# A change to a kernel

A Trainium2 kernel in Tile for eight cores. Each change is traced through the code before it is run; then its result is given, and at the end why.

## The inputs

From the reference program:

~~~python
kernel_name = 'mk_sandwich_d1_jaxref_r8_531cce'
~~~

The reference program's inputs, by name, type and shape, before any split over the cores:

~~~text
L0_attn_x: bfloat16 [4, 1024, 128]
L0_attn_wq: bfloat16 [128, 32]
L0_attn_bq: bfloat16 [32]
L0_attn_wqc: bfloat16 [32, 0]
L0_attn_bqc: bfloat16 [0]
L0_attn_wqr: bfloat16 [128, 128]
L0_attn_bqr: bfloat16 [128]
L0_attn_wkv: bfloat16 [128, 32]
L0_attn_bkv: bfloat16 [32]
L0_attn_wkr: bfloat16 [128, 128]
L0_attn_bkr: bfloat16 [128]
L0_attn_wkc: bfloat16 [32, 0]
L0_attn_bkc: bfloat16 [0]
L0_attn_wv: bfloat16 [32, 128]
L0_attn_bv: bfloat16 [128]
L0_attn_wo: bfloat16 [128, 128]
L0_attn_bo: bfloat16 [128]
L0_ffn_ln_scale: bfloat16 [128]
L0_ffn_ln_bias: bfloat16 [128]
L0_ffn_gate_w: bfloat16 [8, 128]
L0_ffn_Wg: bfloat16 [8, 128, 256]
L0_ffn_Wu: bfloat16 [8, 128, 256]
L0_ffn_Wd: bfloat16 [8, 256, 128]
L0_ffn_sWg: bfloat16 [128, 256]
L0_ffn_sWu: bfloat16 [128, 256]
L0_ffn_sWd: bfloat16 [256, 128]
~~~

## The kernel

This version passes the check below.

~~~python
import math
import numpy as np
import ml_dtypes
import concourse.bass as bass
import concourse.tile as tile
from concourse import mybir
F32 = mybir.dt.float32
BF16 = mybir.dt.bfloat16
ACT = mybir.ActivationFunctionType
ALU = mybir.AluOpType
NE = 8
SCALE = 1.0 / math.sqrt(8.0)
def input_shard_spec():
    return {"L0_attn_x": (("core_a", "core_b"), None, None)}
def _tables():
    inv = 1.0 / 10000.0 ** (np.arange(0, 128, 2, dtype=np.float32) / 128)
    ang = np.arange(1024, dtype=np.float32)[:, None] * inv[None, :]
    emb = np.concatenate([ang, ang], axis=-1)
    cos = np.cos(emb).T.astype(np.float32)
    sin = np.sin(emb).T.astype(np.float32)
    sin[:64] *= -1.0
    cs = np.stack([cos, sin], axis=1)
    own = cs.reshape(128, 2, 4, 128, 2)
    csk = cs.reshape(128, 2, 4, 256)
    csm = np.stack([np.concatenate([csk, own[..., h]], axis=3).transpose(0, 2, 1, 3)
                    for h in range(2)])
    i = np.arange(128)[:, None] % 64
    k = np.arange(128)[None, :]
    ml = np.stack([np.where((k - h + 1) // 2 - 1 == i, -30000.0, 0.0) for h in range(2)])
    mr = (i >= np.arange(64)[None, :]).astype(np.float32)
    dm = np.concatenate([ml, np.stack([mr, mr])], axis=2)
    bf = ml_dtypes.bfloat16
    return csm.astype(bf), dm.astype(bf)
def kernel(tc, ins, outs):
    nc = tc.nc
    out = outs[0]
    g = {k: ins["L0_" + k] for k in (
        "attn_x", "attn_wqr", "attn_bqr", "attn_wkv", "attn_bkv", "attn_wkr", "attn_bkr",
        "attn_wv", "attn_bv", "attn_wo", "attn_bo", "ffn_ln_scale", "ffn_ln_bias",
        "ffn_gate_w", "ffn_Wg", "ffn_Wu", "ffn_Wd", "ffn_sWg", "ffn_sWu", "ffn_sWd")}
    x = g["attn_x"]
    csm_np, dm_np = _tables()
    csm_d = nc.inline_tensor(csm_np, name="csm_tab")
    dm_d = nc.inline_tensor(dm_np, name="dm_tab")
    idb_d = nc.inline_tensor(np.eye(128).astype(ml_dtypes.bfloat16), name="idb_tab")
    idf_d = nc.inline_tensor(np.eye(128).astype(np.float32), name="idf_tab")
    pm = np.zeros((128, 8), np.float32)
    for p in range(128):
        pm[p, (p // 8) % 8] = 1.0
    pm_d = nc.inline_tensor(np.repeat(pm[:, :, None], 128, axis=2).astype(ml_dtypes.bfloat16), name="pm_tab")
    half = nc.sync.partition_id() % 2
    half_pe = nc.tensor.partition_id() % 2
    from contextlib import ExitStack
    with ExitStack() as es:
        cst = es.enter_context(tc.sbuf_pool(name="cst", bufs=1))
        wrk = es.enter_context(tc.sbuf_pool(name="wrk", bufs=2))
        hpool = es.enter_context(tc.sbuf_pool(name="hp", bufs=4))
        ppool = es.enter_context(tc.sbuf_pool(name="pp", bufs=8))
        big = es.enter_context(tc.psum_pool(name="big", bufs=2))
        accp = es.enter_context(tc.psum_pool(name="accp", bufs=1))
        gup = es.enter_context(tc.psum_pool(name="gup", bufs=2))
        sml = es.enter_context(tc.psum_pool(name="sml", bufs=1))
        def T(shape, dt, name):
            return cst.tile(shape, dt, name=name)
        xk = T([128, 8, 128], BF16, "xk")
        xr = x[0].rearrange("(j p) e -> p j e", p=128)
        idb = T([128, 128], BF16, "idb")
        wk = T([128, 192], BF16, "wk")
        wq = T([128, 192], BF16, "wq")
        csm = T([128, 4, 2, 384], BF16, "csm")
        brow = T([128, 4, 192], BF16, "brow")
        oneb = T([128, 256], BF16, "oneb")
        rowb = T([10, 128], BF16, "rowb")
        wkv = T([128, 128], BF16, "wkv")
        wv = T([128, 128], BF16, "wv")
        xo = T([128, 4, 128], BF16, "xo")
        dm = T([128, 192], BF16, "dm")
        pmk = T([128, 8, 128], BF16, "pmk")
        idf = T([128, 128], F32, "idf")
        wob = T([128, 128], BF16, "wob")
        bo1 = T([1, 128], BF16, "bo1")
        vz = T([128, 8, 4, 160], BF16, "vz")
        epsc = T([128, 1], F32, "epsc")
        dum = T([128, 1], F32, "dum")
        EN = mybir.EngineType
        ends = {}
        def later(inst, eng):
            tc.add_manual_dep(inst.ins, ends[eng].ins.name, NOSYNC, reason="after the head")
            return inst
        NOSYNC = mybir.DependencyInfo(mybir.DependencyClass.NoSync, mybir.DependencyReason.DATA)
        with tc.manual_schedule(engines={EN.DVE, EN.PE, EN.Activation, EN.Pool}):
            nc.vector.memset(epsc[:], 1e-5)
            nc.vector.memset(oneb[:], 1.0)
            nc.gpsimd.memset(brow[:].bitcast(F32), 0.0)
            nc.gpsimd.memset(wkv[:], 0.0)
            nc.gpsimd.memset(wv[:], 0.0)
            dps = sml.tile([128, 512], F32, name="dps", tag="sml")
            nc.tensor.matmul(dps[:, 0:128], lhsT=oneb[:, 0:128], rhs=oneb[:].rearrange("p (a w) -> p a w", a=2)[:, bass.ds(half_pe, 1), :], start=True, stop=True)
            for n in range(22):
                nc.tensor.matmul(dps[:, 0:256], lhsT=oneb[:, 0:128], rhs=oneb[:], start=True, stop=True)
            for j in range(8):
                nc.vector.memset(vz[:, j].bitcast(F32), 0.0)
            mhalf = T([128, 8], F32, "mhalf")
            nc.gpsimd.memset(mhalf[:], -0.5)
            nc.sync.dma_start(out=xk[:, 0:2, :], in_=xr[:, 0:2, :])
            nc.scalar.activation(dum[:], epsc[:], ACT.Gelu)
            nc.sync.dma_start(out=xk[:, 2:4, :], in_=xr[:, 2:4, :])
            nc.sync.dma_start(out=wk[:, 0:128], in_=g["attn_wkr"][:, :])
            nc.gpsimd.dma_start(out=brow[0:1, 0, 0:128], in_=g["attn_bkr"][:].unsqueeze(0))
            nc.gpsimd.dma_start(out=brow[0:1, 1, 0:128], in_=g["attn_bqr"][:].unsqueeze(0))
            nc.sync.dma_start(out=wq[:, 0:128], in_=g["attn_wqr"][:, :])
            nc.scalar.dma_start(out=xk[:, 4:8, :], in_=xr[:, 4:8, :])
            nc.scalar.dma_start(out=idb[:], in_=idb_d[:, :])
            nc.gpsimd.dma_start(out=brow[0:1, 2, 0:32], in_=g["attn_bkv"][:].unsqueeze(0))
            nc.gpsimd.dma_start(out=brow[0:1, 3, 0:128], in_=g["attn_bv"][:].unsqueeze(0))
            nc.sync.dma_start(out=csm[:, 0], in_=csm_d[bass.ds(half, 1), :, 0].squeeze(0))
            nc.scalar.dma_start(out=wkv[:, 0:32], in_=g["attn_wkv"][:, :])
            nc.sync.dma_start(out=csm[:, 1], in_=csm_d[bass.ds(half, 1), :, 1].squeeze(0))
            nc.sync.dma_start(out=wv[0:32, :], in_=g["attn_wv"][:, :])
            nc.sync.dma_start(out=pmk[:], in_=pm_d[:, :, :])
            nc.sync.dma_start(out=csm[:, 2:4], in_=csm_d[bass.ds(half, 1), :, 2:4].squeeze(0))
            nc.sync.dma_start(out=dm[:], in_=dm_d[bass.ds(half, 1), :, :].squeeze(0))
            nc.sync.dma_start(out=wob[:], in_=g["attn_wo"][:, :])
            nc.sync.dma_start(out=bo1[:], in_=g["attn_bo"][:].unsqueeze(0))
            nc.sync.dma_start(out=rowb[0:8, :], in_=g["ffn_gate_w"][:, :])
            nc.sync.dma_start(out=rowb[8:9, :], in_=g["ffn_ln_scale"][:].unsqueeze(0))
            nc.sync.dma_start(out=rowb[9:10, :], in_=g["ffn_ln_bias"][:].unsqueeze(0))
            nc.sync.dma_start(out=xo[:], in_=x[0].rearrange("(c p h) e -> h p c e", p=128, h=2)[bass.ds(half, 1)].squeeze(0))
            nc.sync.dma_start(out=idf[:], in_=idf_d[:, :])
            WG = T([128, 9, 256], BF16, "WG")
            WU = T([128, 9, 256], BF16, "WU")
            WD = T([128, 9, 2, 128], BF16, "WD")
            nc.sync.dma_start(out=WG[:, 8, :], in_=g["ffn_sWg"][:, :])
            nc.sync.dma_start(out=WU[:, 8, :], in_=g["ffn_sWu"][:, :])
            nc.sync.dma_start(out=WD[:, 8], in_=g["ffn_sWd"][:, :].rearrange("(i p) d -> p i d", p=128))
            nc.sync.dma_start(out=WG[:, 0:8, :], in_=g["ffn_Wg"].rearrange("n e i -> e n i"))
            nc.sync.dma_start(out=WU[:, 0:8, :], in_=g["ffn_Wu"].rearrange("n e i -> e n i"))
            for i in range(2):
                nc.sync.dma_start(out=WD[:, 0:8, i, :], in_=g["ffn_Wd"][:, 128 * i:128 * i + 128, :].rearrange("n p d -> p n d"))
            st = T([128, 8, 6], F32, "st")
            mv = T([128, 8, 2], F32, "mv")
            rs = T([128, 8], F32, "rs")
            sd = T([128, 8], F32, "sd")
            xn = T([128, 8, 128], BF16, "xn")
            xnT = T([128, 8, 128], BF16, "xnT")
            xnv = xnT[:].rearrange("p j (r h) -> p j h r", h=2)
            kq = T([128, 4, 384], BF16, "kq")
            qz = T([128, 8, 512], BF16, "qz")
            ckv = T([128, 1024], BF16, "ckv")
            gelus = []
            slow = [False]
            kqm = T([128, 3, 384], BF16, "kqm")
            kqx = T([128, 3], F32, "kqx")
            hb = T([128, 16], BF16, "hb")
            gflag = T([1, 1], mybir.dt.int32, "gflag")
            def bound():
                later(nc.vector.tensor_tensor(kqm[:, 0:2], kq[:, 0:2, :], kq[:, 2:4, :], ALU.max), "DVE")
                nc.vector.tensor_tensor(kqm[:, 2], kqm[:, 0], kqm[:, 1], ALU.max)
                nc.vector.reduce_max(kqx[:], kqm[:, 2].rearrange("p (n w) -> p n w", w=128), axis=mybir.AxisListType.X)
                later(nc.gpsimd.memset(hb[:], 0.0), "Pool")
                for i in range(2):
                    later(nc.gpsimd.tensor_copy(hb[64 * i:64 * i + 64, 8 * i:8 * i + 8], pmk[64 * i:64 * i + 64, :, 0]), "Pool")
                nc.vector.tensor_scalar(kqx[:], kqx[:], 1.0e15, 0.25, ALU.min, ALU.max)
                nc.gpsimd.tensor_tensor(yb[0][:, 128:130], kqx[:, 0:2], kqx[:, 2:3].to_broadcast([128, 2]), ALU.mult)
            def verdict():
                bd = sml.tile([16, 16], F32, name="bd", tag="sml")
                nc.tensor.matmul(bd[:], lhsT=hb[:], rhs=ev[0][:, :, 128:130], start=True, stop=True)
                over = wrk.tile([16, 16], F32, name="over")
                cnt = wrk.tile([16, 1], F32, name="cnt")
                nc.vector.tensor_scalar(over[:], bd[:], 60.0 * math.sqrt(8.0), None, ALU.is_gt)
                nc.vector.reduce_sum(cnt[:], over[:], axis=mybir.AxisListType.X)
                yield
                tot = sml.tile([1, 1], F32, name="tot", tag="sml")
                nc.tensor.matmul(tot[:], lhsT=cnt[:], rhs=ones[0:16, 0:1], start=True, stop=True)
                nc.vector.tensor_copy(gflag[:], tot[:])
                yield
            def st_stats(s):
                for j in (2 * s, 2 * s + 1):
                    nc.vector.bn_stats(st[:, j, :], xk[:, j, :])
                for j in (2 * s, 2 * s + 1):
                    nc.vector.bn_aggr(mv[:, j, :], st[:, j, :])
                sl = slice(2 * s, 2 * s + 2)
                nc.vector.tensor_scalar(sd[:, sl], mv[:, sl, 1], 1e-5, None, ALU.add)
                ends["Pool"] = nc.gpsimd.tensor_tensor(rs[:, sl], sd[:, sl], mhalf[:, 0:2], ALU.pow)
            tps = {}
            def st_norm(s):
                sl = slice(2 * s, 2 * s + 2)
                pool_, tag_ = ((gup, "gu"), (gup, "gu"), (accp, "acc"), (sml, "sml"))[s]
                tp = tps[s] = pool_.tile([128, 2, 128], BF16, name="tp", tag=tag_)
                for i in range(2):
                    j = 2 * s + i
                    nc.vector.tensor_scalar(xn[:, j, :], xk[:, j, :], mv[:, j, 0:1], rs[:, j:j + 1], ALU.subtract, ALU.mult)
                    nc.tensor.transpose(tp[:, i, :], xn[:, j, :], idb[:])
            Ms, bbs, vvs, ts = {}, {}, {}, {}
            def st_xnT(s):
                nc.scalar.copy(xnT[:, 2 * s:2 * s + 2, :], tps[s][:])
            def st_mm(s):
                bb = bbs[s] = gup.tile([128, 512], F32, name="bb", tag="gu")
                M = Ms[s] = big.tile([128, 2, 512], F32, name="M", tag="big")
                for i in (1, 0):
                    for (w_, n, c0, wd, rhs) in ((wk, 0, 0, 256, xnT[:, 2 * s:2 * s + 2, :]),
                                                 (wq, 1, 256, 128, xnv[:, 2 * s:2 * s + 2, bass.ds(half_pe, 1), :])):
                        o = bb[:, c0:c0 + wd] if i else M[:, 0, c0:c0 + wd]
                        nc.tensor.matmul(o, lhsT=w_[:, 64 * i:64 * i + 128], rhs=rhs, start=True, stop=False)
                        nc.tensor.matmul(o, lhsT=brow[:, n, 64 * i:64 * i + 128], rhs=oneb[:, 0:wd], start=False, stop=True)
                nc.tensor.matmul(M[:, 1, 0:256], lhsT=wkv[:], rhs=xnT[:, 2 * s:2 * s + 2, :], start=True, stop=False)
                nc.tensor.matmul(M[:, 1, 0:256], lhsT=brow[:, 2, 0:128], rhs=oneb[:], start=False, stop=True)
            def st_bt(s):
                bt = hpool.tile([128, 384], BF16, name="bt")
                t1 = hpool.tile([128, 384], BF16, name="t1")
                t2 = hpool.tile([128, 384], BF16, name="t2")
                ts[s] = t1, t2
                nc.scalar.copy(bt[:], bbs[s][:, 0:384])
                ts[s] += (bt,)
                if s < 3:
                    ends["Pool"] = nc.gpsimd.tensor_tensor(t2[:], bt[:], csm[:, s, 1, :], ALU.mult)
            def st_t1(s):
                nc.vector.tensor_tensor(ts[s][0][:], Ms[s][:, 0, 0:384], csm[:, s, 0, :], ALU.mult)
            def st_add(s):
                if s == 3:
                    nc.vector.tensor_tensor(ts[s][1][:], ts[s][2][:], csm[:, s, 1, :], ALU.mult)
                nc.vector.tensor_add(ts[s][0][:], ts[s][0][:], ts[s][1][:])
            def st_kq(s):
                gelus.append(nc.scalar.activation(kq[:, s, :], ts[s][0][:], ACT.Gelu))
            def st_ckv(s):
                gelus.append(nc.scalar.activation(ckv[:, 256 * s:256 * s + 256], Ms[s][:, 1, 0:256], ACT.Gelu))
            def st_qz(s):
                nc.vector.tensor_tensor(qz[:, :, 128 * s:128 * s + 128], kq[:, s, 256:384].unsqueeze(1).to_broadcast([128, 8, 128]), pmk[:], ALU.mult)
            def st_v(s):
                if s % 2 == 0:
                    pool_, tag_ = ((accp, "acc"), (sml, "sml"))[s // 2]
                    vvs[s] = pool_.tile([128, 2, 2, 128], F32, name="vv", tag=tag_)
                    vvs[s + 1] = vvs[s]
                for i in range(2):
                    j = 2 * s + i
                    ends["PE"] = nc.tensor.matmul(vvs[s][:, s % 2, i, :], lhsT=ckv[:, 128 * j:128 * j + 128], rhs=wv[:], start=True, stop=True)
            def st_vz(s):
                for i in range(2):
                    j = 2 * s + i
                    ends["DVE"] = nc.vector.tensor_copy(vz[:, j].rearrange("p r (m w) -> p r m w", w=40)[:, :, :, 0:8],
                                          vvs[s][:, s % 2, i, :].rearrange("p (r m d) -> p r m d", r=4, m=4))
            def fill(n, pool_=sml, tag_="sml"):
                d = pool_.tile([128, 512], F32, name="dps", tag=tag_)
                for _ in range(n):
                    nc.tensor.matmul(d[:, 0:256], lhsT=oneb[:, 0:128], rhs=oneb[:], start=True, stop=True)
            st_stats(0)
            nc.gpsimd.tensor_copy(wk[:, 128:192], wk[:, 0:64])
            nc.gpsimd.tensor_copy(brow[0:1, 0:2, 128:192], brow[0:1, 0:2, 0:64])
            st_stats(1)
            nc.gpsimd.tensor_copy(wq[:, 128:192], wq[:, 0:64])
            st_norm(0)
            st_xnT(0)
            fill(2)
            st_stats(2)
            st_norm(1)
            st_xnT(1)
            st_mm(0)
            st_stats(3)
            st_norm(2)
            st_bt(0)
            st_xnT(2)
            st_mm(1)
            st_norm(3)
            st_t1(0)
            st_bt(1)
            st_ckv(0)
            st_xnT(3)
            st_mm(2)
            st_t1(1)
            st_add(0)
            st_bt(2)
            st_kq(0)
            fill(4, accp, "acc")
            st_ckv(1)
            st_mm(3)
            st_t1(2)
            st_add(1)
            st_bt(3)
            st_kq(1)
            st_ckv(2)
            st_v(0)
            fill(4)
            st_t1(3)
            st_add(2)
            st_qz(0)
            st_kq(2)
            st_ckv(3)
            st_v(1)
            st_add(3)
            st_kq(3)
            st_v(2)
            st_v(3)
            fill(4, gup, "gu")
            st_vz(0)
            st_qz(1)
            st_vz(1)
            st_qz(2)
            st_qz(3)
            st_vz(2)
            st_vz(3)
        em = T([128, 4, 32], BF16, "em")
        ones = T([128, 128], F32, "ones")
        ebase = T([128, 16], F32, "ebase")
        gco = T([128, 8], F32, "gco")
        mr8 = T([128, 4, 8], F32, "mr8")
        later(nc.gpsimd.memset(em[:], 0.0), "Pool")
        for m in range(4):
            later(nc.gpsimd.memset(em[:, m, 8 * m:8 * m + 8], 1.0), "Pool")
        later(nc.gpsimd.memset(ones[:], 1.0), "Pool")
        later(nc.gpsimd.memset(ebase[:], math.e), "Pool")
        later(nc.gpsimd.memset(mr8[:], 3.0e38), "Pool")
        later(nc.gpsimd.memset(gco[:, 0:2], 1.0 + 1e-5), "Pool")
        later(nc.gpsimd.memset(gco[:, 2:8], 1e-5), "Pool")
        wst = T([128, 6], F32, "wst")
        wmv = T([128, 2], F32, "wmv")
        wo32 = T([128, 128], F32, "wo32")
        bo32 = T([1, 128], F32, "bo32")
        colb = T([128, 10], F32, "colb")
        gws = T([128, 8], F32, "gws")
        gwl = T([128, 8], F32, "gwl")
        gcb = T([128, 8], F32, "gcb")
        bst = T([1, 6], F32, "bst")
        bob = T([128, 128], F32, "bob")
        bmv = T([1, 2], F32, "bmv")
        bvc = T([128, 1], F32, "bvc")
        def consts():
            later(nc.vector.bn_stats(wst[:], wob[:]), "DVE")
            nc.vector.bn_aggr(wmv[:], wst[:])
            nc.vector.tensor_scalar(wo32[:], wob[:], wmv[:, 0:1], None, ALU.subtract)
            later(nc.vector.bn_stats(bst[:], bo1[:]), "DVE")
            nc.vector.bn_aggr(bmv[:], bst[:])
            nc.vector.tensor_scalar(bo32[:], bo1[:], bmv[:, 0:1], None, ALU.subtract)
            cb_ps = sml.tile([128, 10], BF16, name="cb_ps", tag="sml")
            pe(nc.tensor.transpose(cb_ps[:], rowb[:], idb[0:10, 0:10]))
            nc.vector.tensor_copy(colb[:], cb_ps[:])
            yield
            bc_ps = sml.tile([128, 1], F32, name="bc_ps", tag="sml")
            pe(nc.tensor.matmul(bc_ps[:], lhsT=brow[:, 3, 0:128], rhs=oneb[:, 0:1], start=True, stop=True))
            nc.vector.tensor_copy(bvc[:], bc_ps[:])
            yield
            bw_ps = sml.tile([1, 128], F32, name="bw_ps", tag="sml")
            pe(nc.tensor.matmul(bw_ps[:], lhsT=bvc[:], rhs=wo32[:], start=True, stop=True))
            nc.vector.tensor_add(bo32[:], bo32[:], bw_ps[:])
            yield
            bb_ps = sml.tile([128, 128], F32, name="bb_ps", tag="sml")
            pe(nc.tensor.matmul(bb_ps[:], lhsT=ones[0:1, :], rhs=bo32[:], start=True, stop=True))
            nc.vector.tensor_copy(bob[:], bb_ps[:])
            nc.vector.tensor_scalar(gws[:], colb[:, 0:8], colb[:, 8:9], None, ALU.mult)
            nc.vector.tensor_scalar(gwl[:], colb[:, 0:8], colb[:, 9:10], None, ALU.mult)
            gc_ps = sml.tile([128, 8], F32, name="gc_ps", tag="sml")
            yield
            pe(nc.tensor.matmul(gc_ps[:], lhsT=ones[:], rhs=gwl[:], start=True, stop=True))
            nc.vector.tensor_copy(gcb[:], gc_ps[:])
            yield
            bound()
        yb = [T([128, 130 if c == 0 else 128], BF16, f"yb{c}") for c in range(4)]
        ev = [T([128, 8, 130 if c == 0 else 128], BF16, f"ev{c}") for c in range(4)]
        ysl = T([128, 4, 128], BF16, "ysl")
        evs = T([128, 8, 512], BF16, "evs")
        ccs = ExitStack()
        es.callback(ccs.close)
        cc = ccs.enter_context(tc.collective(replica_groups=[list(range(8))], shared_outs=[e_[:] for e_ in ev], sems=4))
        ov = out.rearrange("b (c p h) e -> c p b h e", p=128, h=2)
        def share(c):
            inc = cc.remote_dma_broadcast_einops(ev[c][:], yb[c][:], remote_sem=cc.sems[c], repeat="R p f -> S p R f")
            cc.wait_inc(cc.sems[c], inc, acquire=[ev[c][:]])
            if c < 3:
                stores(c, ev[c][:, :, 0:128])
        def stores(c, src):
            sv = src.rearrange("p (b h) e -> p b h e", h=2)
            if c == 0 or slow[0] and c < 3:
                for h in range(2):
                    (nc.gpsimd if slow[0] else nc.sync).dma_start(out=ov[c, :, :, h], in_=sv[:, :, h])
            else:
                nc.sync.dma_start(out=ov[c], in_=sv)
        def groups_of(c):
            per_m = [[(m, j, 2 * c if j <= 2 * c else 2 * c + 1, 128 if j <= 2 * c else 64) for j in range(2 * c + 2)] for m in range(4)]
            if c == 0:
                gs = [per_m[0] + per_m[1], per_m[2] + per_m[3]]
            elif c == 1:
                gs = per_m
            elif c == 2:
                gs = []
                for h in range(2):
                    gs += [per_m[2 * h][0:4], per_m[2 * h + 1][0:4], per_m[2 * h][4:6] + per_m[2 * h + 1][4:6]]
            else:
                gs = []
                for m in range(4):
                    gs += [per_m[m][0:4], per_m[m][4:8]]
            res = []
            for gr in gs:
                o, lst = 0, []
                for (m, j, q0, w) in gr:
                    lst.append((m, j, q0, w, o))
                    o += w
                res.append((lst, o))
            return res
        def emit_scores(c, lst, W):
            Ps = []
            for rp in range(2):
                S = big.tile([128, 2, 512], F32, name="S", tag="big")
                P = ppool.tile([128, 2, 512], BF16, name="P")
                for (m, j, q0, w, off) in lst:
                    for i in range(2):
                        pe(nc.tensor.matmul(S[:, i, off:off + w],
                                            lhsT=kq[64 * i:64 * i + 64, j // 2, 128 * (j % 2):128 * (j % 2) + 128],
                                            rhs=qz[64 * i:64 * i + 64, 4 * rp + m, 64 * q0:64 * q0 + w], start=True, stop=(j < 2 * c),
                                            skip_group_check=True))
                    if j >= 2 * c:
                        for i in range(2):
                            pe(nc.tensor.matmul(S[:, i, off:off + 64], lhsT=dm[64 * i:64 * i + 64, 0:128], rhs=dm[64 * i:64 * i + 64, 128:192],
                                                start=False, stop=True, skip_group_check=True))
                exps.append(nc.scalar.activation(P[:, :, 0:W], S[:, :, 0:W], ACT.Exp, scale=SCALE))
                ei = exps[-1]
                if c == 0:
                    for gi_ in gelus:
                        tc.add_manual_dep(ei.ins, gi_.ins.name, mybir.DependencyInfo(mybir.DependencyClass.NoSync, mybir.DependencyReason.DATA),
                                          reason="table order")
                Ps.append(P)
                yield Ps
        accs, started = {}, {}
        last_pe = [None]
        exps = []
        pe_order = [True]
        def pe(inst):
            if pe_order[0]:
                if last_pe[0] is not None:
                    tc.add_manual_dep(inst.ins, last_pe[0].ins.name, NOSYNC, reason="PE order")
                last_pe[0] = inst
            return inst
        def emit_av(c, lst, Ps, last):
            if c not in accs:
                accs[c] = accp.tile([128, 2, 128], F32, name="acc", tag="acc")
                started[c] = [False] * 4
            acc = accs[c]
            for idx, (m, j, q0, w, off) in enumerate(lst):
                c0 = 64 * (q0 - 2 * c)
                for t in range(2):
                    for r in range(4):
                        lw = vz[:, j, r, 32 * m:32 * m + 32] if t == 0 else em[:, m, :]
                        pe(nc.tensor.matmul(acc[32 * r:32 * r + 32, t, c0:128], lhsT=lw, rhs=Ps[r % 2][:, r // 2, off:off + w],
                                            start=not started[c][r], stop=(last and idx == len(lst) - 1 and t == 1),
                                            skip_group_check=True))
                        started[c][r] = True
        def ln_stats(src, name, sqrt=False):
            s6 = wrk.tile([128, 6], F32, name=name + "s6")
            m2 = wrk.tile([128, 2], F32, name=name + "m2")
            v = wrk.tile([128, 1], F32, name=name + "v")
            r_ = wrk.tile([128, 1], F32, name=name + "r")
            nc.vector.bn_stats(s6[:], src)
            nc.vector.bn_aggr(m2[:], s6[:])
            if sqrt:
                nc.scalar.activation(v[:], m2[:, 1:2], ACT.Sqrt, bias=epsc[:])
                nc.vector.reciprocal(r_[:], v[:])
            else:
                nc.vector.tensor_scalar(v[:], m2[:, 1:2], 1e-5, None, ALU.add)
                nc.gpsimd.tensor_tensor(r_[:], v[:], mhalf[:, 0:1], ALU.pow)
            return m2, r_
        fs = {}
        work = []
        finals = []
        def front(c, src, f):
            m2, r_ = ln_stats(src, "a")
            yield
            x1 = f["x1"] = wrk.tile([128, 128], F32, name="x1")
            nc.vector.scalar_tensor_tensor(x1[:], in0=src, scalar=r_[:], in1=xo[:, c, :], op0=ALU.mult, op1=ALU.add)
            m1, r1 = ln_stats(x1[:], "b")
            yield
            xf = f["xf"] = wrk.tile([128, 128], F32, name="xf")
            (nc.gpsimd if c < 3 else nc.vector).tensor_scalar(xf[:], x1[:], m1[:, 0:1], r1[:], ALU.subtract, ALU.mult)
            rv = wrk.tile([128, 1], F32, name="rv")
            r2 = f["r2"] = wrk.tile([128, 1], F32, name="r2")
            nc.gpsimd.tensor_tensor(rv[:], r1[:], r1[:], ALU.mult)
            nc.gpsimd.tensor_tensor(rv[:], rv[:], m1[:, 1:2], ALU.mult)
            nc.gpsimd.tensor_scalar(rv[:], rv[:], 1.0, 1e-5, ALU.mult, ALU.add)
            nc.gpsimd.tensor_tensor(r2[:], rv[:], mhalf[:, 0:1], ALU.pow)
            yield
        def project(oT):
            a_ps = sml.tile([128, 128], F32, name="a_ps", tag="sml")
            pe(nc.tensor.matmul(a_ps[:], lhsT=oT[:], rhs=wo32[:], start=True, stop=True))
            a_sb = wrk.tile([128, 128], F32, name="a_sb")
            nc.vector.tensor_add(a_sb[:], a_ps[:], bob[:])
            return a_sb
        def logits(c, f):
            lt = f["lt"] = wrk.tile([128, 16], F32, name="lt")
            nc.vector.scalar_tensor_tensor(lt[:, 0:8], in0=f["lg_ps"][:], scalar=f["r2"][:], in1=gcb[:], op0=ALU.mult, op1=ALU.add)
            nc.vector.max(lt[:, 8:16], lt[:, 0:8])
        def select(c, f):
            nsel = wrk.tile([128, 8], F32, name="nsel")
            msel = f["msel"] = wrk.tile([128, 8], F32, name="msel")
            nc.vector.tensor_copy(mr8[:, c, 0:2], f["lt"][:, 8:10])
            nc.vector.match_replace(out=nsel[:], in_to_replace=mr8[:, c, :], in_values=f["lt"][:, 0:8], imm_value=3.0e38)
            nc.vector.tensor_scalar(msel[:], nsel[:], 3.0e38, None, ALU.is_equal)
        def weights(f, ex):
            w = wrk.tile([128, 8], F32, name="w")
            s2 = wrk.tile([128, 1], F32, name="s2")
            nc.vector.scalar_tensor_tensor(w[:], in0=ex[:, 8:16], scalar=1.0, in1=gco[:], op0=ALU.mult, op1=ALU.mult, accum_out=s2[:])
            nc.vector.reciprocal(s2[:], s2[:])
            nc.vector.scalar_tensor_tensor(w[:], in0=ex[:, 0:8], scalar=s2[:], in1=f["msel"][:], op0=ALU.mult, op1=ALU.mult)
            f["w"] = w
        def guarded():
            slow[0] = True
            del work[:], tq[:], hq[:], finals[:]
            neg = T([128, 256], F32, "neg")
            msk = T([128, 2, 128], mybir.dt.uint32, "msk")
            mps = gup.tile([128, 512], F32, name="mps", tag="gu")
            nc.vector.memset(neg[:], -1.0e37)
            nc.vector.memset(msk[0:64, 1, :], 1)
            nc.vector.memset(msk[64:128, 0, :], 0)
            for a in range(2):
                nc.tensor.matmul(mps[64 * a:64 * a + 64, 0:128], lhsT=dm[64 * a:64 * a + 64, 128:192], rhs=dm[64 * a:64 * a + 64, 0:128], start=True, stop=True)
                nc.vector.tensor_scalar(msk[64 * a:64 * a + 64, a, :], mps[64 * a:64 * a + 64, 0:128], -1.0, None, ALU.is_lt)
            for c in range(4):
                nk = 2 * c + 2
                op = sml.tile([128, 2, 128], F32, name="oa_s", tag="sml")
                for m in range(4):
                    for r in range(4):
                        i, m8 = r // 2, 4 * (r % 2) + m
                        S = big.tile([128, 1024], F32, name="S_s", tag="big")
                        for s in range(c + 1):
                            nc.tensor.matmul(S[:, 256 * s:256 * s + 256], lhsT=qz[64 * i:64 * i + 64, m8, 128 * c:128 * c + 128],
                                             rhs=kq[64 * i:64 * i + 64, s, 0:256], start=True, stop=True)
                        nc.vector.copy_predicated(S[:, 256 * c:256 * c + 256], msk[:].rearrange("p a k -> p (a k)"), neg[:])
                        mx = wrk.tile([128, 1], F32, name="mx_s")
                        nc.vector.reduce_max(mx[:], S[:, 0:128 * nk], axis=mybir.AxisListType.X)
                        nc.vector.tensor_scalar(mx[:], mx[:], -SCALE, None, ALU.mult)
                        Pq = wrk.tile([128, 1024], BF16, name="P_s")
                        nc.scalar.activation(Pq[:, 0:128 * nk], S[:, 0:128 * nk], ACT.Exp, scale=SCALE, bias=mx[:])
                        pt = gup.tile([128, 8, 128], BF16, name="pt_s", tag="gu")
                        for j in range(nk):
                            nc.tensor.transpose(pt[:, j, :], Pq[:, 128 * j:128 * j + 128], idb[:])
                        Pk = wrk.tile([128, 8, 128], BF16, name="Pk_s")
                        nc.scalar.copy(Pk[:, 0:nk], pt[:, 0:nk])
                        for t in range(2):
                            for j in range(nk):
                                lw = vz[:, j, r, 32 * m:32 * m + 32] if t == 0 else em[:, m, :]
                                nc.tensor.matmul(op[32 * r:32 * r + 32, t, :], lhsT=lw, rhs=Pk[:, j, :], start=(m == 0 and t == 0 and j == 0),
                                                 stop=(m == 3 and t == 1 and j == nk - 1), skip_group_check=True)
                oa = wrk.tile([128, 2, 128], F32, name="oa")
                nc.vector.tensor_copy(oa[:], op[:])
                for _ in chain(c, oa):
                    pass
                while work or tq or hq:
                    unit_experts()
                while finals:
                    step(finals)
            with tc.collective(replica_groups=[list(range(8))], shared_outs=[evs[:]], sems=1) as c2:
                inc = c2.remote_dma_broadcast_einops(evs[:], ysl[:].rearrange("p c e -> p (c e)"), remote_sem=c2.sems[0], repeat="R p f -> S p R f")
                c2.wait_inc(c2.sems[0], inc, acquire=[evs[:]])
            for c in range(3):
                stores(c, evs[:, :, 128 * c:128 * c + 128])
            nc.vector.tensor_copy(ev[3][:], evs[:, :, 384:512])
        def chain(c, oa):
            f = fs[c] = {}
            rden = wrk.tile([128, 128], F32, name="rden")
            oT = wrk.tile([128, 128], F32, name="oT")
            nc.vector.reciprocal(rden[:, 0:64], oa[:, 1, 0:64])
            yield
            yield
            nc.vector.reciprocal(rden[:, 64:128], oa[:, 1, 64:128])
            nc.gpsimd.tensor_mul(oT[:], oa[:, 0, :], rden[:])
            yield
            yield
            yield
            yield
            yield
            a_sb = project(oT)
            fr = front(c, a_sb[:], f)
            next(fr)
            yield
            yield
            next(fr)
            yield
            yield
            next(fr)
            yield
            yield
            yield
            yield
            yield
            yield
            xfp = sml.tile([128, 128], F32, name="xfp", tag="sml")
            pe(nc.tensor.transpose(xfp[:], f["xf"][:], idf[:]))
            xfT = wrk.tile([128, 128], F32, name="xfT")
            xfb = f["xfb"] = wrk.tile([128, 128], BF16, name="xfb")
            nc.vector.tensor_copy(xfT[:], xfp[:])
            nc.vector.tensor_copy(xfb[:], xfT[:])
            yield
            work.extend((c, e) for e in (8, 0, 1, 2, 3, 4, 5, 6, 7))
            f["fo"] = [wrk.tile([128, 128], F32, name=f"fo{n}") for n in range(2)]
            f["used"] = [False, False]
            yield
            lg_ps = f["lg_ps"] = sml.tile([128, 8], F32, name="lg_ps", tag="sml")
            pe(nc.tensor.matmul(lg_ps[:], lhsT=xfT[:], rhs=gws[:], start=True, stop=True))
            logits(c, f)
            nmx = wrk.tile([128, 1], F32, name="nmx")
            nc.vector.tensor_scalar(nmx[:], f["lt"][:, 8:9], -1.0, None, ALU.mult)
            select(c, f)
            yield
            ex = wrk.tile([128, 16], F32, name="ex")
            nc.scalar.activation(ex[:], f["lt"][:], ACT.Exp, bias=nmx[:])
            yield
            yield
            yield
            weights(f, ex)
            yield
        def add_y(f, n, e, y):
            fo, used = f["fo"][n], f["used"]
            if e == 8 and not pe_order[0]:
                nc.scalar.copy(fo[:], y)
            elif e == 8:
                nc.vector.tensor_copy(fo[:], y)
            elif not used[n] and not pe_order[0]:
                nc.scalar.activation(fo[:], y, ACT.Copy, scale=f["w"][:, e:e + 1])
            elif not used[n]:
                nc.vector.tensor_scalar(fo[:], y, f["w"][:, e:e + 1], None, ALU.mult)
            else:
                nc.vector.scalar_tensor_tensor(fo[:], in0=y, scalar=f["w"][:, e:e + 1], in1=fo[:], op0=ALU.mult, op1=ALU.add)
            used[n] = True
        def down(y, h_, e_, first=True, last=True):
            for i in range(2):
                pe(nc.tensor.matmul(y, lhsT=h_[:, 128 * i:128 * i + 128], rhs=WD[:, e_, i, :], start=(first and i == 0), stop=(last and i == 1)))
        def gate_up(o, c, e, xu=None):
            xb = fs[c]["xfb"][:]
            for k_, W_, x_ in ((0, WG, xb), (1, WU, xb if xu is None else xu)):
                for i in range(2):
                    pe(nc.tensor.matmul(o[:, 256 * k_ + 128 * i:256 * k_ + 128 * i + 128], lhsT=W_[:, e, 128 * i:128 * i + 128], rhs=x_,
                                        start=True, stop=True))
        def final(c):
            f = fs[c]
            fo = f["fo"][0]
            if f["used"][1]:
                nc.vector.tensor_add(fo[:], fo[:], f["fo"][1][:])
            m3, r3 = ln_stats(fo[:], "c", c == 3 and not slow[0])
            yield
            eng = nc.gpsimd if c < 3 else nc.vector
            eng.tensor_scalar(fo[:], fo[:], m3[:, 0:1], r3[:], ALU.subtract, ALU.mult)
            eng.tensor_add(ysl[:, c] if slow[0] else yb[c][:, 0:128], fo[:], f["x1"][:])
            if not slow[0]:
                share(c)
            yield
        tq, hq = [], []
        def unit_experts():
            new, y = None, None
            if work:
                c, e = work.pop(0)
                gu = gup.tile([128, 512], F32, name="gu", tag="gu")
                gate_up(gu, c, e)
                th = hpool.tile([128, 256], BF16, name="th")
                nc.scalar.activation(th[:], gu[:, 0:256], ACT.Tanh, scale=0.5)
                new = (c, e, gu, th)
            if hq:
                c2, e2, h2 = hq.pop(0)
                y = sml.tile([128, 128], F32, name="y1", tag="sml")
                down(y[:], h2, e2)
            if tq:
                product()
            if y is not None:
                add_y(fs[c2], 0, e2, y[:])
                if e2 == 7:
                    finals.append(final(c2))
            if new:
                tq.append(new)
        def product():
            c1, e1, gu1, th1 = tq.pop(0)
            h1 = hpool.tile([128, 256], BF16, name="h1")
            nc.vector.scalar_tensor_tensor(h1[:], in0=th1[:], scalar=1.0, in1=gu1[:, 0:256], op0=ALU.add, op1=ALU.mult)
            nc.vector.scalar_tensor_tensor(h1[:], in0=h1[:], scalar=0.5, in1=gu1[:, 256:512], op0=ALU.mult, op1=ALU.mult)
            hq.append((c1, e1, h1))
        def step(q):
            while q:
                try:
                    return next(q[0]) or 0
                except StopIteration:
                    q.pop(0)
            return 0
        sets = [(c, lst, W, gi == len(groups_of(c)) - 1) for c in range(4) for gi, (lst, W) in enumerate(groups_of(c))]
        cg = [consts()]
        avq = []
        cq = []
        def flush_av(u):
            if avq and (u is None or avq[0][0] <= u):
                _, c, lst, Ps, last = avq.pop(0)
                emit_av(c, lst, Ps, last)
                if last and c < 3:
                    oa = wrk.tile([128, 2, 128], F32, name="oa")
                    nc.vector.tensor_copy(oa[:], accs[c][:])
                    cq.append(chain(c, oa))
        EN = mybir.EngineType
        u = 0
        warmups = {1: 8, 2: 0, 3: 0}
        for (c, lst, W, lastg) in sets:
            for rp, Ps in enumerate(emit_scores(c, lst, W)):
                if u in warmups:
                    if u == 1:
                        wps = gup.tile([128, 512], F32, name="wps", tag="gu")
                    for _ in range(warmups[u]):
                        pe(nc.tensor.matmul(wps[:, 0:256], lhsT=oneb[:, 0:128], rhs=oneb[:], start=True, stop=True))
                flush_av(u)
                if u >= 3:
                    step(cg)
                step(cq)
                step(cq)
                unit_experts()
                step(finals)
                u += 1
            h = (len(lst) + 1) // 2
            avq.append((u + 1, c, lst[:h], Ps, False))
            avq.append((u + 2, c, lst[h:], Ps, lastg))
        while avq:
            flush_av(None)
        while cq:
            step(cq)
        pe_order[0] = False
        with tc.manual_schedule(engines={EN.DVE, EN.PE, EN.Activation, EN.Pool}):
            def tail_experts(c, items, slots, scaled=()):
                f = fs[c]
                pairs = [items[i:i + 2] for i in range(0, len(items), 2)]
                ys = []
                acc = None
                slots = list(slots)
                def new_y():
                    slots.append(slots.pop(0))
                    pool_, tag_ = slots[-1]
                    return pool_.tile([128, 2, 128], F32, name="y", tag=tag_)
                def load(pair):
                    gu = big.tile([128, 2, 512], F32, name="gu2", tag="big")
                    for _ in range(dummies[0]):
                        nc.tensor.matmul(gu[:, 0, :], lhsT=qz[:, 0, 0:128], rhs=qz[:, 1, :], start=True, stop=True)
                    for n, e in enumerate(pair):
                        gate_up(gu[:, n], c, e, f["xs"][:, scaled.index(e), :] if e in scaled else None)
                    th = hpool.tile([128, 2, 256], BF16, name="th2")
                    nc.scalar.activation(th[:, 0:len(pair)], gu[:, 0:len(pair), 0:256], ACT.Silu)
                    return pair, gu, th
                def sums():
                    for n, e, y in ys.pop(0):
                        add_y(f, n, e, y)
                nxt = load(pairs.pop(0)) if pairs else None
                yield
                mine = [h for h in hq if h[0] == c]
                if mine:
                    y = new_y()
                    for n, (_, e_, h_) in enumerate(mine):
                        down(y[:, n, :], h_, e_)
                    ys.append([(n, e_, y[:, n, :]) for n, (_, e_, h_) in enumerate(mine)])
                loaded = [nxt] if nxt else []
                if pairs:
                    loaded.append(load(pairs.pop(0)))
                while loaded:
                    pair, gu, th = loaded.pop(0)
                    n2 = len(pair)
                    h1 = hpool.tile([128, 2, 256], BF16, name="h2")
                    nc.vector.tensor_mul(h1[:, 0:n2], th[:, 0:n2], gu[:, 0:n2, 256:512])
                    plain = [(n, e) for n, e in enumerate(pair) if e not in scaled]
                    if plain:
                        y = new_y()
                    for n, e in plain:
                        down(y[:, n, :], h1[:, n], e)
                    for n, e in enumerate(pair):
                        if e in scaled:
                            if acc is None:
                                acc = new_y()
                            down(acc[:, 0, :], h1[:, n], e, e == scaled[0], e == scaled[-1])
                    while c == 3 and ys and "w" not in f:
                        yield True
                    early = c == 3 and bool(ys)
                    if early:
                        sums()
                    if pairs:
                        while set(scaled) & set(pairs[0]) and "xs" not in f:
                            yield True
                        loaded.append(load(pairs.pop(0)))
                    yield
                    while len(ys) == 1 and "w" not in f:
                        yield True
                    if ys and not early:
                        sums()
                        yield
                    if plain:
                        ys.append([(n, e, y[:, n, :]) for n, e in plain])
                while "w" not in f:
                    yield True
                while ys:
                    if len(ys) == 1 and len(ys[0]) == 1 and f["used"][1]:
                        nc.vector.tensor_add(f["fo"][0][:], f["fo"][0][:], f["fo"][1][:])
                        f["used"][1] = False
                    sums()
                if acc is not None:
                    nc.vector.tensor_add(f["fo"][0][:], f["fo"][0][:], f["fo"][1][:])
                    f["used"][1] = False
                    nc.vector.tensor_add(f["fo"][0][:], f["fo"][0][:], acc[:, 0, :])
                yield from final(c)
            def tail_chain(c, warm):
                f = fs[c] = {}
                rden = wrk.tile([128, 128], F32, name="rden")
                oT = wrk.tile([128, 128], F32, name="oT")
                oa = accs[c]
                nc.vector.reciprocal(rden[:, 0:64], oa[:, 1, 0:64])
                nc.vector.reciprocal(rden[:, 64:128], oa[:, 1, 64:128])
                nc.vector.tensor_mul(oT[:], oa[:, 0, :], rden[:])
                warm(3)
                a_ps = sml.tile([128, 128], F32, name="a_ps", tag="sml")
                nc.tensor.matmul(a_ps[:], lhsT=oT[:], rhs=wo32[:], start=True, stop=True)
                d = accp.tile([128, 512], F32, name="dps", tag="acc")
                keep.append(d)
                yield 1
                a_sb = wrk.tile([128, 128], F32, name="a_sb")
                nc.vector.tensor_add(a_sb[:], a_ps[:], bob[:])
                vd = verdict()
                for n, _ in enumerate(front(c, a_sb[:], f)):
                    if n < 2:
                        if n == 0:
                            next(vd)
                        yield 3 if n == 0 else 1
                spin(8)
                xfp = sml.tile([128, 128], F32, name="xfp", tag="sml")
                nc.tensor.transpose(xfp[:], f["xf"][:], idf[:])
                spin(5)
                xfT = wrk.tile([128, 128], F32, name="xfT")
                xfb = f["xfb"] = wrk.tile([128, 128], BF16, name="xfb")
                nc.vector.tensor_copy(xfT[:], xfp[:])
                next(vd)
                nc.scalar.copy(xfb[:], xfp[:])
                xft = wrk.tile([128, 128], BF16, name="xft")
                nc.scalar.copy(xft[:], f["xf"][:])
                f["fo"] = [wrk.tile([128, 128], F32, name=f"fo{n}") for n in range(2)]
                f["used"] = [False, False]
                lg_ps = f["lg_ps"] = sml.tile([128, 8], F32, name="lg_ps", tag="sml")
                nc.tensor.matmul(lg_ps[:], lhsT=xfT[:], rhs=gws[:], start=True, stop=True)
                last = tail_experts(c, [8, 0, 1, 2, 3, 4, 5, 6, 7], [(sml, "sml"), (gup, "gu")], up_scaled)
                next(last)
                yield 1
                eq.append(last)
                logits(c, f)
                ex = wrk.tile([128, 16], F32, name="ex")
                dl = wrk.tile([128, 8], F32, name="dl")
                nc.vector.tensor_scalar(dl[:], f["lt"][:, 0:8], f["lt"][:, 8:9], None, ALU.subtract)
                nc.gpsimd.tensor_tensor(ex[:, 0:8], ebase[:, 0:8], dl[:], ALU.pow)
                select(c, f)
                yield 2
                next(last)
                spin(3)
                nc.vector.max(ex[:, 8:16], ex[:, 0:8])
                weights(f, ex)
                dg = wrk.tile([128, len(up_scaled), 128], BF16, name="dg")
                xs = f["xs"] = wrk.tile([128, len(up_scaled), 128], BF16, name="xs")
                for n, e in enumerate(up_scaled):
                    if n < 2:
                        nc.scalar.activation(dg[:, n, :], idb[:], ACT.Copy, scale=f["w"][:, e:e + 1])
                    else:
                        nc.vector.tensor_scalar(dg[:, n, :], idb[:], f["w"][:, e:e + 1], None, ALU.mult)
                for n, e in enumerate(up_scaled):
                    nc.tensor.matmul(keep[0][:, 128 * n:128 * n + 128], lhsT=xft[:], rhs=dg[:, n, :], start=True, stop=True)
                nc.scalar.copy(xs[:].rearrange("p n t -> p (n t)"), keep[0][:, 0:128 * len(up_scaled)])
                next(last)
                next(last)
                yield 0
            keep = []
            up_scaled = (4, 5, 6, 7)
            def spin(n):
                for _ in range(2 * n):
                    nc.tensor.matmul(keep[0][:, 0:128], lhsT=oneb[:, 0:128], rhs=oneb[:, 0:128], start=True, stop=True)
            def warm(n):
                d = gup.tile([128, 512], F32, name="dps", tag="gu")
                for _ in range(n):
                    nc.tensor.matmul(d[:, 0:512], lhsT=qz[:, 0, 0:128], rhs=qz[:, 1, :], start=True, stop=True)
            left = [e for (c_, e) in work]
            while tq:
                product()
            dummies = [0]
            eq = finals + [tail_experts(2, left, [(gup, "gu"), (gup, "gu")], up_scaled)]
            def piece():
                for gen in list(eq):
                    try:
                        if not next(gen):
                            return gen
                    except StopIteration:
                        eq.remove(gen)
                return None
            f2 = fs[2]
            xft2 = wrk.tile([128, 128], BF16, name="xft")
            dg2 = wrk.tile([128, 4, 128], BF16, name="dg")
            nc.gpsimd.tensor_copy(xft2[:], f2["xf"][:])
            nc.gpsimd.tensor_tensor(dg2[:], idb[:].unsqueeze(1).to_broadcast([128, 4, 128]),
                                    f2["w"][:, 4:8].unsqueeze(2).to_broadcast([128, 4, 128]), ALU.mult)
            c2gen = eq[-1]
            next(c2gen)
            for n in tail_chain(3, warm):
                for _ in range(n):
                    piece()
                if "xs" not in f2:
                    xs2 = f2["xs"] = wrk.tile([128, 4, 128], BF16, name="xs")
                    st2 = keep[0]
                    for n_ in range(4):
                        nc.tensor.matmul(st2[:, 128 * n_:128 * n_ + 128], lhsT=xft2[:], rhs=dg2[:, n_, :], start=True, stop=True)
                    nc.scalar.copy(xs2[:].rearrange("p n t -> p (n t)"), st2[:])
            dummies[0] = 0
            while eq:
                piece()
                spin(2)
        ccs.close()
        fl = nc.values_load(gflag[0:1, 0:1], min_val=0, max_val=256, skip_runtime_bounds_check_because="a count of 256 comparisons")
        with tc.If(fl > 0, preferred_fallthrough_block=False):
            guarded()
        stores(3, ev[3][:])
~~~

## The check

Each version is built for the chip and then run in the instruction-level simulator with its race detector on. The run must end, and the outputs must be finite and agree with the reference within bounds. A version can fail by a data race, a semaphore race, a deadlock, NaN or inf, wrong values, a read of memory that it has not written, or a refusal by the build. The simulator fills memory that was never written with NaN and refuses most reads of bytes that still belong to an earlier tile. Tile gives a tile its slot at its first write; tiles of one tag take their slots in the order in which the code first writes them, while other ready work may be reordered; a deadlock over slots is found when the kernel is built. The race detector takes semaphore waits and drains, with what follows from them, as order. Queue order serves between TensorE's matmuls and transposes, except in the row-tile case below; on another engine it does not order a compute instruction's write after an earlier compute instruction's read, whatever the distance. It also counts as data races, when nothing orders them, two engines on one PSUM bank and 32-partition quadrant, reads included; two matmuls from different row tiles of one tiling mode into one bank and quadrant; and two Pool instructions in which different Q7 cores both read or both write the same 16 partitions, the cores being counted from each operand's start partition. A wait on an engine's compute instruction covers its earlier compute instructions. Most reads of SBUF or PSUM bytes last written under another tensor's name are refused, padding included.

## Change 1, to the kernel above

~~~diff
--- before.py
+++ after.py
@@ -812,14 +812,13 @@
                         if n == 0:
                             next(vd)
                         yield 3 if n == 0 else 1
-                spin(8)
+                spin(2)
                 xfp = sml.tile([128, 128], F32, name="xfp", tag="sml")
                 nc.tensor.transpose(xfp[:], f["xf"][:], idf[:])
-                spin(5)
+                spin(3)
                 xfT = wrk.tile([128, 128], F32, name="xfT")
                 xfb = f["xfb"] = wrk.tile([128, 128], BF16, name="xfb")
                 nc.vector.tensor_copy(xfT[:], xfp[:])
-                next(vd)
                 nc.scalar.copy(xfb[:], xfp[:])
                 xft = wrk.tile([128, 128], BF16, name="xft")
                 nc.scalar.copy(xft[:], f["xf"][:])
@@ -839,6 +838,7 @@
                 select(c, f)
                 yield 2
                 next(last)
+                next(vd)
                 spin(3)
                 nc.vector.max(ex[:, 8:16], ex[:, 0:8])
                 weights(f, ex)
~~~

### Trace

1. Hunks in order.
 - `spin(8)` becomes `spin(2)`: 16 filler matmuls into `keep[0]` (tag "acc") become 4.
 - `spin(5)` becomes `spin(3)`: 10 become 6.
 - The second `next(vd)` leaves its place after `tensor_copy(xfT[:], xfp[:])`. It covers tile `tot` [1,1] on tag "sml", one TensorE matmul, and a VectorE copy into `gflag`.
 - The same `next(vd)` is put back after `yield 2` and `next(last)`, before `spin(3)`, `nc.vector.max(ex[:, 8:16]...)` and `weights(f, ex)`.

2. Spins. `keep[0]` is the `dps` tile on accp. Each filler is `start=True, stop=True` from `oneb`, which is written in the head. The later `keep[0]` matmuls for `xs` also use `start=True`, so no value depends on the count. TensorE writes to one bank in queue order, so fewer fillers alter time only.

3. Operands of the moved piece. `cnt` is written by `reduce_sum` in the first `next(vd)`, at n == 0 of `front`. `ones` is written before the loop. `cnt` is a `wrk` tile with its own name, and `verdict` is called once, so nothing replaces it. `gflag` is still copied inside the manual block, and `values_load` follows after `ccs.close()`. The data are sound; what remains is the slot.

4. Order of "sml" tiles (`bufs=1`) in `tail_chain(3)` before the change: `a_ps`, `bd`, `xfp`, `tot`, `lg_ps`, then the experts' `y`. Each one's last reader is written before the next one's first write. After the change `lg_ps` follows `xfp`, whose readers are the `xfT` copy and the `xfb` copy, both already emitted. `logits` reads `lg_ps` before `yield 2`. Up to here the chain remains drainable.

5. Question: is an "sml" tile live when `tot` is first written? `last = tail_experts(c, [8, 0, ..., 7], [(sml, "sml"), (gup, "gu")], up_scaled)`. Pairs are [8,0], [1,2], [3,4], [5,6], [7]. The first `next(last)` only does `load([8,0])` and yields.
 The second resume: `mine` is empty, because the main loop queues no c = 3 item. It loads [1,2], pops [8,0], and forms `h2`. `plain` is [(0,8),(1,0)], hence `new_y()`. That rotates the slots to [gup, sml] and takes `slots[-1]`, which is sml. `down` writes `y[:,0]` and `y[:,1]`. `ys` is still empty, so `early` is False. The next pair is [3,4]; it meets `scaled` at 4 and "xs" is not in `f`, so `yield True`.
 Whether a `piece()` of `yield 2` or the explicit `next(last)` makes this resume, the generator is parked there: `f["xs"]` is set only after `weights`. So `y` of [8,0] holds the single "sml" slot and has no reader emitted yet.

6. Who frees `y`? `ys.append` comes after the parked yield, and `sums()` later still. There `add_y` gives `nc.scalar.copy(fo[:], y)` for e = 8 and, for e = 0, n = 1, `nc.scalar.activation(fo[:], y, ACT.Copy, scale=f["w"][:, e:e + 1])`. The second reads `w`, which `weights` writes on VectorE.

7. Put in engine order, which `tc.manual_schedule(engines={EN.DVE, EN.PE, EN.Activation, EN.Pool})` fixes as written:
 - TensorE: the `tot` matmul needs the "sml" slot, so it waits for both `add_y` reads of `y`.
 - ScalarE: the e = 0 read needs `w`.
 - VectorE: `nc.vector.tensor_copy(gflag[:], tot[:])` stands before `max` and `weights`, and it waits for the `tot` matmul.
 The loop closes: `tot` matmul → release of `y` → ScalarE read → `w` → VectorE behind the `gflag` copy → `tot` matmul. TensorE closes a second one: the `xs` matmuls into `keep[0]` stand behind `tot`, and the generator's later work follows them.

8. Could another slot open? "sml" has `bufs=1`, and tiles of one tag are first written in code order, so `tot` cannot pass ahead of `y`. Nor can `weights` pass the `gflag` copy inside the manual block. No branch avoids this; it does not depend on timing or data.

9. Weighing: the spins and the data of `verdict` close. The slot cycle over "sml" is certain on every schedule and is met at build, before any simulated value. The forecast is a deadlock, found when slots are assigned.

Verdict before the run: it deadlocks (chance of passing: 3 in 100).

### Result

The version deadlocked.

~~~text
concourse.bass_interp.DeadlockException: Deadlock detected!
Tile tot_2379 (needed by I-2380, InstMatmult from kernel.py::174) is waiting for a slot of tag 'sml' of pool 'sml' (bufs=1); all of that tag's slots are held by y_2374.
If the tiles on a line above must be live at the same time, raise bufs= for their tag or give some of them another tag.
Core 0, ins I-2381, InstTensorCopy from kernel.py::175 deadlocked waiting for instruction I-2380, InstMatmult from kernel.py::174 to complete in instruction I-2381
Core 0, ins I-2382, InstMatmult from kernel.py::862 deadlocked waiting for instruction I-2380, InstMatmult from kernel.py::174 to start in instruction I-2382
Core 0, ins I-2383, InstMatmult from kernel.py::862 deadlocked waiting for instruction I-2382, InstMatmult from kernel.py::862 to start in instruction I-2383
Core 0, ins I-2384, InstMatmult from kernel.py::862 deadlocked waiting for instruction I-2383, InstMatmult from kernel.py::862 to start in instruction I-2384
Core 0, ins I-2388, InstMax from kernel.py::843 deadlocked waiting for instruction I-2381, InstTensorCopy from kernel.py::175 to start in instruction I-2388
Core 0, ins I-2391, InstTensorScalarPtr from kernel.py::497 deadlocked waiting for instruction I-2388, InstMax from kernel.py::843 to complete in instruction I-2391
Core 0, ins I-2392, InstReciprocal from kernel.py::498 deadlocked waiting for instruction I-2391, InstTensorScalarPt
~~~

## Trying a fix

Step 7 found the cycle: `tot_2379` waits for `y_2374`, matmul I-2380 holds copy I-2381, and that holds max I-2388 and `weights`. `tot` must be written before `y`; after `select`, its predecessor `lg_ps` is already read, and the verdict still stays late.

~~~diff
--- before.py
+++ after.py
@@ -837,7 +837,7 @@
                 nc.gpsimd.tensor_tensor(ex[:, 0:8], ebase[:, 0:8], dl[:], ALU.pow)
                 select(c, f)
+                next(vd)
                 yield 2
                 next(last)
-                next(vd)
                 spin(3)
                 nc.vector.max(ex[:, 8:16], ex[:, 0:8])
~~~

At the new place `last` has only loaded its first pair, and `tail_experts(2)` takes its sums from "gu". The slot's holder is `lg_ps`, whose only reader stands in `logits`; `tot` is released by the `gflag` copy before `y` is written. Every wait for the "sml" slot then points to earlier code. No tile or byte is added, and the shorter spins touch no value. The remaining risk is a fault hidden by the deadlock, which looks small. Chance of passing: 94 in 100.

The patched version passed the check.

The run confirms that the slot cycle is gone; it tested no hunk alone, and the patched version was not run on a chip. The patch cures the fault, keeps the fillers cut, and still writes `tot` later than the kernel before change 1 did. "`tot` must be written before `y`" is too strong: after the closing `next(last)` pair, `sums()` has read `y`, so `tot` could stand there.

## Why change 1 failed

The deciding rule comes from the code and the message: the first write of a tile of a one-slot tag must not stand ahead of the instructions that release the slot when these wait behind it on engines that keep written order. Before change 1 `tot` also stood ahead of a reader of `xfp`, the `xfb` copy; that passed because this copy runs on ScalarE and waits for nothing behind `tot`.

On a chip. The build stops while the instructions are being ordered, so no program exists and nothing reaches a chip.

The trace in hindsight. The forecast was right. Steps 5 to 7 decided it and hold. One sentence of step 4 is false: before the change not every last reader was written before the next tile's first write, since `tot` stood ahead of the ScalarE `xfb` copy that reads `xfp`. The forecast does not rest on it.

Step 5 left open whether a `piece()` of `yield 2` or the explicit `next(last)` made `y`. The message alone does not settle it: a parked resume emits nothing, so the numbers would be the same either way. The code does: `tail_experts(2)` stands earlier in `eq` and still has work, so it takes both `piece()` calls of `yield 2`, and the explicit `next(last)` made `y`. The patched version writes `tot` ahead of both.

To carry over. When a use of a one-slot tag is moved past a generator resume, check which tile of that tag the generator leaves unread at its yield, and whether any of that tile's readers, directly or through what they need, waits for an instruction that stands behind the moved one on an engine that keeps written order. A reader that is merely emitted later does no harm.
